# A change to a kernel

A Trainium2 kernel in Tile. Each change is traced through the code before it is run; then its result is given, and at the end why.

## The inputs

From the reference program:

~~~python
kernel_name = 'mk_hybrid_d2_jaxref_r8_a6b881'
~~~

The reference program's inputs, by name, type and shape:

~~~text
L0_attn_a_x: float32 [2, 1024, 128]
L0_attn_a_Wq: float32 [128, 128]
L0_attn_a_bq: float32 [128]
L0_attn_a_Wk: float32 [128, 128]
L0_attn_a_bk: float32 [128]
L0_attn_a_Wv: float32 [128, 128]
L0_attn_a_bv: float32 [128]
L0_attn_a_Wo: float32 [128, 128]
L0_attn_a_bo: float32 [128]
L0_attn_b_wqk: float32 [128, 128]
L0_attn_b_wov: float32 [128, 128]
L0_ffn_gate_w: float32 [8, 128]
L0_ffn_w1: float32 [8, 128, 128]
L0_ffn_b1: float32 [8, 128]
L0_ffn_w2: float32 [8, 128, 128]
L0_ffn_b2: float32 [8, 128]
L0_ffn_w3: float32 [8, 128, 128]
L0_ffn_b3: float32 [8, 128]
L0_ffn_sw1: float32 [256, 128]
L0_ffn_sw2: float32 [256, 128]
L0_ffn_sw3: float32 [128, 256]
L1_attn_a_Wq: float32 [128, 128]
L1_attn_a_bq: float32 [128]
L1_attn_a_Wk: float32 [128, 128]
L1_attn_a_bk: float32 [128]
L1_attn_a_Wv: float32 [128, 128]
L1_attn_a_bv: float32 [128]
L1_attn_a_Wo: float32 [128, 128]
L1_attn_a_bo: float32 [128]
L1_attn_a_pos_emb: float32 [1, 8, 125]
L1_attn_b_qA: float32 [4, 4, 4]
L1_attn_b_qS: float32 [4, 32, 32]
L1_attn_b_qb: float32 [128]
L1_attn_b_kA: float32 [4, 4, 4]
L1_attn_b_kS: float32 [4, 32, 32]
L1_attn_b_kb: float32 [128]
L1_attn_b_vA: float32 [4, 4, 4]
L1_attn_b_vS: float32 [4, 32, 32]
L1_attn_b_vb: float32 [128]
L1_attn_b_oA: float32 [4, 4, 4]
L1_attn_b_oS: float32 [4, 32, 32]
L1_attn_b_ob: float32 [128]
L1_attn_b_g1: float32 [128]
L1_attn_b_b1: float32 [128]
L1_attn_b_g2: float32 [128]
L1_attn_b_b2: float32 [128]
L1_ffn_Wqkv: float32 [6, 128, 3072]
L1_ffn_q_scale: float32 [6, 64]
L1_ffn_k_scale: float32 [6, 64]
L1_ffn_Wo: float32 [6, 1024, 128]
L1_ffn_ln_g: float32 [6, 128]
L1_ffn_ln_b: float32 [6, 128]
L1_ffn_W1: float32 [6, 128, 682]
L1_ffn_b1: float32 [6, 682]
L1_ffn_W2: float32 [6, 341, 128]
L1_ffn_b2: float32 [6, 128]
~~~

## The kernel

This version passes the check below. Parts that the changes do not touch are left out, as marked.

~~~python
import math
from contextlib import ExitStack
import numpy as np
import concourse.bass as bass
import concourse.tile as tile
from concourse import mybir
from concourse.bass import ds, ts
F32 = mybir.dt.float32
BF16 = mybir.dt.bfloat16
AF = mybir.ActivationFunctionType
ALU = mybir.AluOpType
AX = mybir.AxisListType
PSUM = bass.MemoryType.PSUM
P = 128
B, N, D = 2, 1024, 128
T = B * N
NBLK = T // 512
EPS = 1e-5
NEG = -1e30
HEADS, DH, WIN = 16, 8, 64
E = 8
DEPTH, LH, LD, LW = 6, 16, 64, 32
INNER = LH * LD
DI = int(D * 4 * 2 / 3)
QK_SCALE = 8.0
XW = N + 4
NT = N // P
EARLY = ("attn_a0", "ffn0", "attn_b0", "ffn0", "attn_a1")
LATE = ("ffn1", "attn_b1", "ffn1")
LN_EXP = "natural_log_exp_and_others"
FFN_ROWS = (P, P, DI - 2 * P)
class Net:
    def __init__(self, ctx, tc, t):
        self.tc, self.nc, self.t = tc, tc.nc, t
        self.cpool = ctx.enter_context(tc.tile_pool(name="const", bufs=1))
        self.small = ctx.enter_context(tc.tile_pool(name="small", bufs=4))
        self.lnp = ctx.enter_context(tc.tile_pool(name="lnp", bufs=2))
        self.xt = [self.cpool.tile([P, 512], F32, tag=f"xt{i}", name=f"xt{i}") for i in range(NBLK)]
        self.ident = self.load("ident", [P, P])
        self.eps = self.cpool.tile([P, 1], F32, tag="eps", name="eps")
        self.nc.gpsimd.memset(self.eps, EPS)
    def load(self, name, shape, pool=None, src=None, eng=None, tag=None):
        pool = pool or self.cpool
        w = pool.tile(shape, F32, tag=tag or name, name=f"{name}_sb")
        (eng or self.nc.sync).dma_start(w, self.t[name] if src is None else src)
        return w
    def load_rows(self, name, n, pool):
        return self.load(name, [P, n], pool, self.t[name].partition_broadcast(P))
    def load_early(self, pool):
        t = self.t
        def get(name):
            return self.load(name, list(t[name].shape), pool)
        self.w = {n: get(n) for n in ("a0", "a0_mask", "f0", "f0_sel", "b0", "b0_mask", "a1")}
        self.w["a0_bv"] = self.load_rows("a0_bv", D, pool)
        self.w["a1_rows"] = self.load_rows("a1_rows", 3 * D, pool)
    def read_x(self):
        nc = self.nc
        with self.tc.tile_pool(name="rx", bufs=2) as sb, self.tc.tile_pool(
            name="rxp", bufs=2, space=PSUM
        ) as ps:
            for b in range(NBLK):
                xn = sb.tile([P, 4, P], F32, tag="xn", name=f"xin{b}")
                nc.sync.dma_start(xn, self.t["x"][ts(b, 512), :].rearrange("(c p) d -> p c d", p=P))
                tp = ps.tile([P, 4, P], F32, tag="tp", name=f"xinp{b}")
                for c in range(4):
                    nc.tensor.transpose(tp[:, c, :], xn[:, c, :], self.ident)
                nc.scalar.copy(self.xt[b], tp.rearrange("p c d -> p (c d)"))
    def write_x(self):
        nc = self.nc
        with self.tc.tile_pool(name="wx", bufs=2) as sb, self.tc.tile_pool(
            name="wxp", bufs=2, space=PSUM
        ) as ps:
            for b in range(NBLK):
                tp = ps.tile([P, 4, P], F32, tag="tp", name=f"xoutp{b}")
                for c in range(4):
                    nc.tensor.transpose(tp[:, c, :], self.xt[b][:, ts(c, P)], self.ident)
                xn = sb.tile([P, 4, P], F32, tag="xn", name=f"xout{b}")
                nc.vector.tensor_copy(xn, tp)
                nc.sync.dma_start(self.t["out"][ts(b, 512), :].rearrange("(c p) d -> p c d", p=P), xn)
    def norm(self, src, dst, ps, key, gain=None, bias=None):
        self.norm_out(self.norm_in(src, ps, key), dst, ps, key, gain, bias)
    def norm_in(self, src, ps, key, tag="tp", by_exp=False):
        nc = self.nc
        tp = ps.tile([P, 4, P], F32, tag=tag, name=f"ln_in_{key}")
        for c in range(4):
            nc.tensor.transpose(tp[:, c, :], src[:, ts(c, P)], self.ident)
        st = self.small.tile([P, 4, 6], F32, tag="ln_st", name=f"ln_st_{key}")
        mv = self.small.tile([P, 4, 2], F32, tag="ln_mv", name=f"ln_mv_{key}")
# ... lines 89 to 91 left out
        rs = self.small.tile([P, 4], F32, tag="ln_rs", name=f"ln_rs_{key}")
# ... lines 93 to 98 left out
        xn = self.lnp.tile([P, 4, P], F32, tag="ln_xn", name=f"ln_xn_{key}")
# ... lines 100 to 104 left out
    def norm_out(self, xn, dst, ps, key, gain=None, bias=None, tag="tp"):
        nc = self.nc
        tq = ps.tile([P, 4, P], F32, tag=tag, name=f"ln_out_{key}")
        for c in range(4):
            nc.tensor.transpose(tq[:, c, :], xn[:, c, :], self.ident)
        flat = tq.rearrange("p c d -> p (c d)")
        if gain is None:
            nc.scalar.copy(dst, flat)
        else:
            nc.scalar.activation(dst, flat, AF.Identity, bias=bias, scale=gain)
    def to_psum(self, ps, tag, src, name, n=4):
        tp = ps.tile([P, 4, P], F32, tag=tag, name=name)
        for c in range(n):
            self.nc.tensor.transpose(tp[:, c, :], src(c), self.ident)
        return tp
    def attn_a0(self, key):
        nc, tc = self.nc, self.tc
        scale = 1.0 / math.sqrt(DH)
        with ExitStack() as ctx:
            wp = ctx.enter_context(tc.tile_pool(name="a0w", bufs=1))
            sb = ctx.enter_context(tc.tile_pool(name="a0s", bufs=2))
            ps = ctx.enter_context(tc.tile_pool(name="a0ps", bufs=2, space=PSUM))
            wp2 = ctx.enter_context(tc.tile_pool(name="a0av", bufs=1, space=PSUM))
# ... lines 128 to 133 left out
            def blk(b, k):
                return slice(WIN + 512 * k, WIN + 512 * (k + 1))
            xn, qT, kT, v = [], [], [], []
            for b in range(B):
                xn.append(wp.tile([P, WIN + N], F32, tag=f"xn{b}", name=f"a0xn{b}"))
                qT.append(wp.tile([P, 4, N], F32, tag=f"q{b}", name=f"a0q{b}"))
                kT.append(wp.tile([P, 4, WIN + N], F32, tag=f"k{b}", name=f"a0k{b}"))
                v.append(wp.tile([P, N // WIN, D], F32, tag=f"v{b}", name=f"a0v{b}"))
                nc.gpsimd.memset(xn[b][:, 0:WIN], 0.0)
                nc.gpsimd.memset(kT[b][:, :, 0:WIN], 0.0)
            for b in range(B):
                for k in range(2):
                    self.norm(self.xt[2 * b + k], xn[b][:, blk(b, k)], ps, f"{key}_{b}_{k}")
                    for g in range(4):
                        pq = ps.tile([P, 512], F32, tag="sc", name=f"a0pq{b}{k}{g}", bufs=4)
# ... lines 149 to 152 left out
                        pk = ps.tile([P, 512], F32, tag="sc", name=f"a0pk{b}{k}{g}", bufs=4)
# ... lines 154 to 157 left out
                    for c4 in range(2 * k, 2 * k + 2):
                        pv = ps.tile([P, 4, D], F32, tag="sc", name=f"a0pv{b}{c4}", bufs=4)
# ... lines 160 to 167 left out
            avs = [wp2.tile([P, 4, P], F32, tag=f"av{i}", name=f"a0av{i}") for i in range(2)]
            for av in avs:
                nc.vector.memset(av, 0.0)
            for b in range(B):
                for k in range(2):
                    oT = sb.tile([P, 4, 512], F32, tag="oT", name=f"a0oT{b}{k}")
                    for a in range(4 * k, 4 * k + 4):
                        self.chunk_attention(b, a, qT[b], kT[b], v[b], oT[:, :, ts(a - 4 * k, P)], avs[a % 2], mask, scale, sb, ps)
                    y = ps.tile([P, 512], F32, tag="tp", name=f"a0y{b}{k}")
# ... lines 177 to 180 left out
    def chunk_attention(self, b, a, qT, kT, v, oT, av, mask, scale, sb, ps):
        nc = self.nc
        pr = sb.tile([P, 16, P], F32, tag="pr", name=f"a0pr{b}{a}")
        mx = self.small.tile([P, 16], F32, tag="mx16", name=f"a0mx{b}{a}")
        scs = [ps.tile([P, 4, P], F32, tag="sc", name=f"a0sc{b}{a}{j}", bufs=4) for j in range(4)]
# ... lines 186 to 203 left out
        sm = self.small.tile([P, 16], F32, tag="sm16", name=f"a0sm{b}{a}")
        nc.vector.tensor_reduce(sm, pr, AX.X, ALU.add)
        nc.vector.reciprocal(sm, sm)
        nc.gpsimd.tensor_tensor(pr, pr, sm[:, :, None].to_broadcast([P, 16, P]), ALU.mult)
        pT = []
        for j in range(4):
            tp = self.to_psum(ps, "tp", lambda g: pr[:, 4 * j + g, :], f"a0tp{b}{a}{j}")
            t = sb.tile([P, 4, P], F32, tag="pT", name=f"a0pT{b}{a}{j}", bufs=6)
            nc.scalar.copy(t, tp)
            pT.append(t)
        for g in range(4):
            for c in range(2):
                for j in range(4):
                    nc.tensor.matmul(
                        av[ds(32 * j, DH), g, ts(c, WIN)], v[:, 2 * a + c, ts(4 * g + j, DH)],
                        pT[j][:, g, ts(c, WIN)], start=True, stop=True,
                    )
        nc.scalar.copy(oT, av)
    def ffn0(self, key):
        nc, tc = self.nc, self.tc
        NT = T // P
        with ExitStack() as ctx:
            cp = ctx.enter_context(tc.tile_pool(name=f"f0c_{key}", bufs=1))
            sb = ctx.enter_context(tc.tile_pool(name=f"f0s_{key}", bufs=3))
            ps = ctx.enter_context(tc.tile_pool(name=f"f0ps_{key}", bufs=4, space=PSUM))
# ... lines 229 to 237 left out
            lg = ps.tile([P, NT, E], F32, tag="m", name=f"lg_{key}")
            for k in range(NBLK):
                x = cp.tile([P, 512], F32, tag=f"xn{k}", name=f"f0xn_{key}_{k}")
# ... lines 241 to 244 left out
            def tl(name, shape=(P, NT, E)):
                return cp.tile(list(shape), F32, tag=name, name=f"{name}_{key}")
            def over_e(v):
                return v[:, :, None].to_broadcast([P, NT, E])
            s, m = tl("s"), tl("m", (P, NT))
            sel4 = tl("sel", (P, NT, 4, 32))
            nc.gpsimd.memset(sel4, 0.0)
            nc.vector.tensor_reduce(m, lg, AX.X, ALU.max)
            nc.vector.tensor_tensor(s, lg, over_e(m), ALU.subtract)
# ... lines 254 to 273 left out
            for k in range(NBLK):
                tp = ps.tile([P, 4, P], F32, tag="tp", name=f"f0ts_{key}_{k}")
# ... lines 276 to 279 left out
                sT = sb.tile([P, 512], F32, tag="sT", name=f"f0sT_{key}_{k}", bufs=2)
                nc.scalar.copy(sT, tp.rearrange("p c t -> p (c t)"))
                def bank(name, tag="m"):
                    return ps.tile([P, 512], F32, tag=tag, name=f"f0{name}_{key}_{k}")
                def mm(name, l, r):
                    out = bank(name)
                    nc.tensor.matmul(out, l, r, start=True, stop=True)
                    return out
                yz = bank("yz", "tp")
                for c in range(2):
                    p1 = mm(f"s1{c}", sw1[:, ts(c, P)], xn[k])
                    p2 = mm(f"s2{c}", sw2[:, ts(c, P)], xn[k])
                    g = sb.tile([P, 512], F32, tag="h", name=f"f0g_{key}_{k}_{c}")
# ... lines 293 to 296 left out
                for e4 in range(0, E, 4):
# ... lines 298 to 302 left out
                    for r in range(4):
                        x = sb.tile([P, 512], F32, tag="xe", name=f"f0x_{key}_{k}_{e4}_{r}", bufs=6)
                        nc.vector.tensor_tensor(x, pb[r], xn[k], ALU.mult)
                        xe.append(x)
                    for r2 in range(0, 4, 2):
# ... lines 308 to 313 left out
                        for r in range(2):
# ... lines 315 to 317 left out
                            h = sb.tile([P, 512], F32, tag="h", name=f"f0h_{key}_{k}_{e}")
                            nc.scalar.activation(h, ph, AF.Silu, bias=b1[:, e : e + 1])
                            x3 = sb.tile([P, 512], F32, tag="x3", name=f"f0x3_{key}_{k}_{e}")
# ... lines 321 to 324 left out
                            )
                            nc.gpsimd.tensor_tensor(self.xt[k], self.xt[k], x3, ALU.add)
    def attn_b0(self, key):
        nc, tc = self.nc, self.tc
        with ExitStack() as ctx:
            cp = ctx.enter_context(tc.tile_pool(name="b0c", bufs=1))
            sb = ctx.enter_context(tc.tile_pool(name="b0s", bufs=2))
            ps = ctx.enter_context(tc.tile_pool(name="b0ps", bufs=2, space=PSUM))
            wqk, wov = self.w["b0"][:, 0:D], self.w["b0"][:, D : 2 * D]
            causal = self.w["b0_mask"]
            xn = [cp.tile([P, N], F32, tag=f"xn{b}", name=f"b0xn{b}") for b in range(B)]
            qT = [cp.tile([P, N], F32, tag=f"q{b}", name=f"b0q{b}") for b in range(B)]
            xw = [cp.tile([P, N // P, D], F32, tag=f"xw{b}", name=f"b0xw{b}") for b in range(B)]
            for b in range(B):
                for k in range(2):
                    x = xn[b][:, ts(k, 512)]
                    self.norm(self.xt[2 * b + k], x, ps, f"{key}_{b}_{k}")
                    pq = ps.tile([P, 512], F32, tag="tp", name=f"b0pq{b}{k}")
                    nc.tensor.matmul(pq, wqk, x, start=True, stop=True)
                    nc.scalar.copy(qT[b][:, ts(k, 512)], pq)
                    pw = ps.tile([P, 4, D], F32, tag="tp", name=f"b0pw{b}{k}")
# ... lines 346 to 348 left out
            for b in range(B):
                for i in range(N // P):
                    n = P * (i + 1)
                    sc = ps.tile([P, N], F32, tag="sc", name=f"b0sc{b}{i}")
# ... lines 353 to 358 left out
                    mx = self.small.tile([P, 1], F32, tag="bmx", name=f"b0mx{b}{i}")
                    nc.vector.tensor_reduce(mx, sc[:, 0:n], AX.X, ALU.max, negate=True)
                    pr = sb.tile([P, N], F32, tag="pr", name=f"b0pr{b}{i}")
                    sm = self.small.tile([P, 1], F32, tag="bsm", name=f"b0sm{b}{i}")
                    nc.scalar.activation(pr[:, 0:n], sc[:, 0:n], AF.Exp, bias=mx, accum_out=sm)
                    nc.vector.reciprocal(sm, sm)
                    y = ps.tile([P, D], F32, tag="y", name=f"b0y{b}{i}", bufs=1)
                    for c in range(0, i + 1, 4):
                        m = min(4, i + 1 - c)
                        tp = self.to_psum(ps, "tp", lambda j: pr[:, ts(c + j, P)], f"b0tp{b}{i}{c}", m)
                        pT = sb.tile([P, 4, P], F32, tag="pT", name=f"b0pT{b}{i}{c}", bufs=3)
# ... lines 370 to 374 left out
                    o = sb.tile([P, D], F32, tag="o", name=f"b0o{b}{i}")
                    nc.vector.tensor_scalar(o, y, sm, None, ALU.mult)
                    tp = ps.tile([P, 4, P], F32, tag="tp", name=f"b0to{b}{i}")
# ... lines 378 to 380 left out
    def pair_dots(self, sb, qkv, key):
        nc = self.nc
        dots = sb.tile([P, 2, 2, P], F32, tag="dots", name=f"dots_{key}", bufs=1)
        for s in range(2):
            for t in range(2):
                pd = sb.tile([P, 8, P], F32, tag="pd", name=f"pd_{key}_{s}{t}")
                nc.gpsimd.tensor_tensor(
                    pd, qkv[:, ts(s, 8), 0:D], qkv[:, ts(t, 8), D : 2 * D], ALU.mult
                )
# ... lines 390 to 393 left out
    def pair_mix(self, sb, qkv, weight, key):
        nc = self.nc
        out = sb.tile([P, 16, D], F32, tag="mix", name=f"mix_{key}", bufs=1)
        def split(x):
            return x.rearrange("p c (h d) -> p c h d", d=DH)
        for s in range(2):
            part = sb.tile([P, 8, D], F32, tag="pd", name=f"part_{key}_{s}")
            dst = out[:, ts(s, 8), :]
            for t, (eng, to) in enumerate(((nc.vector, dst), (nc.gpsimd, part))):
                wt = weight(s, t).rearrange("p (c h) -> p c h", h=HEADS)
                eng.tensor_tensor(
# ... lines 405 to 409 left out
    def attn_a1(self, key):
        nc, tc = self.nc, self.tc
        scale = 1.0 / DH**0.5
        with ExitStack() as ctx:
            cp = ctx.enter_context(tc.tile_pool(name="a1c", bufs=1))
            sb = ctx.enter_context(tc.tile_pool(name="a1s", bufs=2))
            ps = ctx.enter_context(tc.tile_pool(name="a1ps", bufs=2, space=PSUM))
            w, rows = self.w["a1"], self.w["a1_rows"]
            wqkv, wo, bq, bo = w[:, 0:384], w[:, 384:512], w[:, 512:513], w[:, 513:514]
            emb, heads = w[:, 514:517], w[:, 517:533]
            pe = cp.tile([P, 3, HEADS], F32, tag="pe", name="a1pe")
            nc.gpsimd.tensor_tensor(
                pe, emb[:, :, None].to_broadcast([P, 3, HEADS]),
                heads[:, None, :].to_broadcast([P, 3, HEADS]), ALU.mult,
            )
            qkv = cp.tile([P, 16, 3 * D], F32, tag="qkv", name="a1qkv")
            li = cp.tile([P, 3, 16, HEADS], F32, tag="li", name="a1li")
            for k in range(NBLK):
                x = sb.tile([P, 512], F32, tag="xn", name=f"a1xn{k}")
                self.norm(self.xt[k], x, ps, f"{key}_{k}")
                pq = ps.tile([P, 512], F32, tag="pj", name=f"a1pq{k}", bufs=3)
                nc.tensor.matmul(pq, wqkv[:, 0:D], x, start=True, stop=True)
                qT = sb.tile([P, 512], F32, tag="qT", name=f"a1qT{k}")
                nc.scalar.activation(qT, pq, AF.Identity, bias=bq)
                pl = ps.tile([P, 4, 3, HEADS], F32, tag="pj", name=f"a1pl{k}", bufs=3)
# ... lines 435 to 437 left out
                for c in range(4):
                    pj = ps.tile([P, 3 * D], F32, tag="pj", name=f"a1pj{k}{c}", bufs=3)
                    nc.tensor.matmul(pj, x[:, ts(c, P)], wqkv, start=True, stop=True)
                    nc.vector.tensor_tensor(qkv[:, 4 * k + c, :], pj, rows, ALU.add)
            dots = self.pair_dots(sb, qkv, key)
            def tl(name, n=2):
                return cp.tile([P, n, P], F32, tag=name, name=f"a1{name}")
            gate = cp.tile([P, 2, 2, P], F32, tag="gate", name="a1gate")
# ... lines 446 to 462 left out
            pr = cp.tile([P, 2, 2, P], F32, tag="pr", name="a1pr")
# ... lines 464 to 466 left out
            for k in range(NBLK):
                tp = self.to_psum(ps, "tp", lambda c: mix[:, 4 * k + c, :], f"a1to{k}")
                oT = sb.tile([P, 512], F32, tag="qT", name=f"a1oT{k}")
                nc.scalar.copy(oT, tp.rearrange("p c t -> p (c t)"))
                y = ps.tile([P, 512], F32, tag="pj", name=f"a1y{k}", bufs=3)
                nc.tensor.matmul(y, wo, oT, start=True, stop=True)
                nc.vector.scalar_tensor_tensor(self.xt[k], y, bo, self.xt[k], ALU.add, ALU.add)
    def attn_b1(self, key):
# ... lines 475 to 478 left out
        with ExitStack() as ctx:
            cp = ctx.enter_context(tc.tile_pool(name="b1c", bufs=1))
            sb = ctx.enter_context(tc.tile_pool(name="b1s", bufs=2))
            ps = ctx.enter_context(tc.tile_pool(name="b1ps", bufs=2, space=PSUM))
# ... lines 483 to 486 left out
            w = cp.tile([P, 4, 4, 32], F32, tag="w", name="b1w")
            for n in range(4):
                to = w if n == 0 else sb.tile([P, 4, 4, 32], F32, tag="wn", name=f"b1w{n}")
                nc.gpsimd.tensor_tensor(
                    to, fa[:, :, n, :, None].to_broadcast([P, 4, 4, 32]),
                    fs[:, :, n, None, :].to_broadcast([P, 4, 4, 32]), ALU.mult,
                )
                if n:
                    nc.gpsimd.tensor_tensor(w, w, to, ALU.add)
            wf = w.rearrange("p m j l -> p (m j l)")
            qn = []
            qkv = cp.tile([P, 16, 3 * D], F32, tag="qkv", name="b1qkv")
            for k in range(NBLK):
                x = sb.tile([P, 512], F32, tag="xn", name=f"b1xn{k}")
                self.norm(self.xt[k], x, ps, f"{key}_{k}")
                xq = cp.tile([P, 512], F32, tag=f"qn{k}", name=f"b1qn{k}")
                self.norm(x, xq, ps, f"{key}_{k}q", col[:, 0:1], col[:, 1:2])
                qn.append(xq)
                for c in range(4):
                    pj = ps.tile([P, 3 * D], F32, tag="pj", name=f"b1pj{k}{c}", bufs=3)
                    nc.tensor.matmul(pj[:, 0:D], xq[:, ts(c, P)], wf[:, 0:D], start=True, stop=True)
                    nc.tensor.matmul(
                        pj[:, D : 3 * D], x[:, ts(c, P)], wf[:, D : 3 * D], start=True, stop=True
                    )
                    nc.vector.tensor_tensor(qkv[:, 4 * k + c, :], pj, rows, ALU.add)
            qk = qkv[:, :, 0 : 2 * D]
            nc.scalar.activation(qk, qk, AF.Relu)
            dots = self.pair_dots(sb, qkv, key)
            for s in range(2):
                for t in range(2):
                    both = float(sn[s]) * float(sn[t]) + float(cs[s]) * float(cs[t])
                    nc.vector.tensor_scalar_mul(dots[:, s, t, :], dots[:, s, t, :], both)
            z = cp.tile([P, 2, P], F32, tag="z", name="b1z")
            nc.vector.tensor_tensor(z, dots[:, :, 0, :], dots[:, :, 1, :], ALU.add)
            nc.vector.tensor_scalar_max(z, z, 1e-6)
            nc.vector.reciprocal(z, z)
            for t in range(2):
                nc.vector.tensor_tensor(dots[:, :, t, :], dots[:, :, t, :], z, ALU.mult)
            mix = self.pair_mix(sb, qkv, lambda s, t: dots[:, s, t, :], key)
            for k in range(NBLK):
                tp = self.to_psum(ps, "tp", lambda c: mix[:, 4 * k + c, :], f"b1to{k}")
                nc.vector.tensor_tensor(qn[k], tp.rearrange("p c t -> p (c t)"), qn[k], ALU.add)
                o = sb.tile([P, 512], F32, tag="xn", name=f"b1o{k}")
                self.norm(qn[k], o, ps, f"{key}_{k}o", col[:, 2:3], col[:, 3:4])
                y = ps.tile([P, 512], F32, tag="pj", name=f"b1y{k}", bufs=3)
                nc.tensor.matmul(y, wf[:, 3 * D : 4 * D], o, start=True, stop=True)
                nc.vector.scalar_tensor_tensor(o, y, col[:, 4:5], o, ALU.add, ALU.add)
                nc.gpsimd.tensor_tensor(self.xt[k], self.xt[k], o, ALU.add)
    def ffn1(self, key):
        with ExitStack() as ctx:
            Layers(ctx, self, key).run()
class Layers:
    def __init__(self, ctx, net, key):
        self.net, self.nc, self.tc, self.t, self.key = net, net.nc, net.tc, net.t, key
        self.small, self.ident = net.small, net.ident
        nc = self.nc
        def pool(name, bufs, **kw):
            return ctx.enter_context(self.tc.tile_pool(name=f"{name}_{key}", bufs=bufs, **kw))
        cp = pool("f1c", 1)
        self.wp = pool("f1w", 2)
        self.qp = pool("f1q", 2)
        self.sp = pool("f1s", 2)
        self.hp = pool("f1h", 2)
        self.ps = pool("f1ps", 2, space=PSUM)
        self.pj = pool("f1pj", 4, space=PSUM)
        self.cols = net.load("f1_cols", [P, DEPTH, 9], cp)
        mask = net.load("band", [P, 2, 64], cp)
        self.wide = cp.tile([P, 2, 512], BF16, tag="wide", name=f"wide_{key}")
        nc.vector.tensor_copy(
            self.wide.rearrange("p n (h k) -> p n h k", k=64),
            mask[:, :, None, :].to_broadcast([P, 2, 8, 64]),
        )
        self.identb = cp.tile([P, 32], BF16, tag="identb", name=f"identb_{key}")
        nc.gpsimd.memset(self.identb, 0.0)
        for r in range(2):
            rows = slice(64 * r, 64 * r + 32)
            nc.vector.tensor_copy(self.identb[rows, :], self.ident[rows, rows])
        self.least = cp.tile([P, 2], F32, tag="least", name=f"least_{key}")
        nc.gpsimd.memset(self.least[:, 0:1], 1e-24)
        nc.gpsimd.memset(self.least[:, 1:2], -1e-24)
        self.x = [
            [cp.tile([P, XW], F32, tag=f"x{b}{n}", name=f"x_{key}_{b}{n}") for n in range(2)]
            for b in range(B)
        ]
        for b in range(B):
            for x in self.x[b]:
                nc.gpsimd.memset(x[64:128, 0:1], 0.0)
        self.w = {}
        self.rot = {}
        self.st = {}
    def run(self):
        nc, net = self.nc, self.net
        self.load_layer(0)
        self.load_ffn(0)
        for b in range(B):
            for k in range(2):
                src = self.hp.tile([P, 512], F32, tag="fxn", name=f"xn_{self.key}_{b}_{k}")
                net.norm(net.xt[2 * b + k], src, self.ps, f"{self.key}_{b}_{k}")
                x = self.x[b][0]
                nc.vector.tensor_copy(x[0:64, ts(k, 512)], src[0:64, :])
                nc.vector.tensor_copy(x[64:128, ds(1 + 512 * k, 512)], src[64:128, :])
        EngineType = mybir.EngineType
        with self.tc.manual_schedule(
            engines={EngineType.PE, EngineType.Activation, EngineType.DVE, EngineType.Pool}
        ):
            nc.scalar.preload_act_table_set(LN_EXP)
            self.turns()
        for b in range(B):
            for k in range(2):
                dst = net.xt[2 * b + k]
                for lo, col in ((0, 0), (64, 1)):
                    rows = slice(lo, lo + 64)
                    nc.vector.tensor_tensor(
                        dst[rows, :], dst[rows, :], self.x[b][0][rows, ds(col + 512 * k, 512)], ALU.add
                    )
    def turns(self):
        last = DEPTH * B * NT
        for n in range(-2, last + 6):
            def do(stage, m, *args):
                if 0 <= m < last:
                    stage(m, *args)
            do(self.outputs, n - 1)
            do(self.scores, n)
            do(self.front, n + 2, 0, 0)
            do(self.project_v, n + 1, 0)
            do(self.features, n - 1, 0)
            do(self.front, n + 2, 0, 1)
            do(self.features, n - 1, 1)
            do(self.exps, n)
            do(self.project_v, n + 1, 1)
            do(self.rotate, n + 2, 0)
            do(self.heads, n + 1, 0, 0)
            do(self.front, n + 2, 1, 0)
            do(self.sums, n)
            do(self.heads, n + 1, 0, 1)
            do(self.project_out, n - 1)
            do(self.probabilities, n, 0)
            for part in range(5):
                m = n - 5 - part
                if m % 4 == 0:
                    do(self.gated, m, part)
            do(self.probabilities, n, 1)
            do(self.front, n + 2, 1, 1)
            do(self.heads, n + 1, 1, 0)
            do(self.rotate, n + 2, 1)
            do(self.heads, n + 1, 1, 1)
            do(self.norms, n + 2)
    def load_layer(self, i):
        nc, t, key = self.nc, self.t, self.key
        w = {}
        w["qkv"] = self.wp.tile([P, 3 * INNER], F32, tag="wqkv", name=f"wqkv_{key}_{i}")
        for c in range(3):
            nc.sync.dma_start(w["qkv"][:, ts(c, INNER)], t["Wqkv"][i, :, ts(c, INNER)])
        w["qks"] = self.wp.tile([P, 4 * LD], F32, tag="qks", name=f"qks_{key}_{i}")
        nc.sync.dma_start(w["qks"], t["qk_scale"][i : i + 1, :].partition_broadcast(P))
        w["o"] = self.wp.tile([P, 8, D], F32, tag="wo", name=f"wo_{key}_{i}")
        nc.sync.dma_start(w["o"], t["Wo"][i].rearrange("(c p) e -> p c e", p=P))
        self.w[i] = w
    def load_ffn(self, i):
        nc, t, key, w = self.nc, self.t, self.key, self.w[i]
        w["1"] = self.wp.tile([P, 2 * DI], F32, tag="w1", name=f"w1_{key}_{i}", bufs=1)
        nc.sync.dma_start(w["1"], t["W1"][i])
        w["2"] = self.wp.tile([P, 3, D], F32, tag="w2", name=f"w2_{key}_{i}", bufs=1)
        nc.sync.dma_start(w["2"][:, 0:2, :], t["W2"][i, 0:256, :].rearrange("(c p) e -> p c e", p=P))
        nc.sync.dma_start(w["2"][0 : DI - 256, 2, :], t["W2"][i, 256:DI, :])
    def load_rotary(self, i, half):
        nc = self.nc
        rot = self.wp.tile([P, 4, 4 * LD], F32, tag=f"rot{half}", name=f"rot_{self.key}_{i}_{half}", bufs=1)
        nc.sync.dma_start(rot, self.t["rotary"][:, ts(half, 4), :])
        nc.gpsimd.tensor_tensor(
            rot, rot, self.w[i]["qks"][:, None, :].to_broadcast([P, 4, 4 * LD]), ALU.mult
        )
        self.rot[i, half] = rot
    @staticmethod
    def place(m):
        return m // (B * NT), m // NT % B, m % NT
    def name(self, m):
        return "{}_{}_{}_{}".format(self.key, *self.place(m))
    def front(self, m, s, u):
        nc, qp = self.nc, self.qp
        i, b, a = self.place(m)
        key, half = self.name(m), [P, LH, LD // 2]
        if (s, u) == (0, 0):
            if a % 4 == 0 and b == 0:
                self.load_rotary(i, a // 4)
            st = self.st[m] = {"r": []}
            st["ss"] = self.small.tile([P, 32], F32, tag="ss", name=f"ss_{key}")
        st = self.st[m]
        if u == 0:
            for n in ("sq", "t1", "t2"):
                st[n] = qp.tile([P, 2, LH, LD // 2], F32, tag=n, name=f"{n}_{key}_{s}")
        sq, t1, t2 = st["sq"], st["t1"], st["t2"]
        tabs = self.rot[i, a // 4][:, a % 4, :].rearrange("p (k s d) -> p k s d", k=2, d=LD)[:, :, s, :]
        pj = self.pj.tile(half, F32, tag="pj", name=f"pj_{key}_{s}_{u}")
        nc.tensor.matmul(
            pj.rearrange("p h d -> p (h d)"), self.x[b][0][:, ts(a, P)],
            self.w[i]["qkv"][:, ds(INNER * s + 512 * u, 512)], start=True, stop=True,
        )
        nc.scalar.activation(sq[:, u], pj, AF.Square)
        for k, to in ((0, t1[:, u]), (1, t2[:, 1 - u])):
            w = u if k == 0 else 1 - u
            nc.vector.tensor_tensor(
                to, pj, tabs[:, k, None, ts(w, LD // 2)].to_broadcast(half), ALU.mult
            )
    def rotate(self, m, s):
        nc, st, key = self.nc, self.st[m], self.name(m)
        sq = st["sq"]
        nc.gpsimd.tensor_tensor(sq[:, 0], sq[:, 0], sq[:, 1], ALU.add)
        nc.vector.tensor_reduce(st["ss"][:, ts(s, LH)], sq[:, 0], AX.X, ALU.add)
        r = self.qp.tile([P, LH, 2, LD // 2], F32, tag="raw", name=f"raw_{key}_{s}", bufs=4)
        nc.gpsimd.tensor_tensor(r.rearrange("p h u d -> p u h d"), st["t1"], st["t2"], ALU.add)
        st["r"].append(r.rearrange("p h u d -> p h (u d)"))
    def norms(self, m):
        nc, st = self.nc, self.st[m]
        rn = self.small.tile([P, 32], F32, tag="rn", name=f"rn_{self.name(m)}")
        nc.scalar.activation(rn, st["ss"], AF.Relu, bias=self.least[:, 1:2])
        nc.scalar.activation(rn, rn, AF.Ln, bias=self.least[:, 0:1])
        nc.scalar.activation(rn, rn, AF.Exp, scale=-0.5)
        for s, r in enumerate(st["r"]):
            nc.gpsimd.tensor_tensor(
                r, r, rn[:, ts(s, LH), None].to_broadcast([P, LH, LD]), ALU.mult
            )
    def heads(self, m, s, c):
        nc, qp = self.nc, self.qp
        key, st = self.name(m), self.st[m]
        a = self.place(m)[2]
        if (s, c) == (0, 0):
            st["q"] = qp.tile([P, 8, P], F32, tag="qT", name=f"qT_{key}")
            if a == 0:
                st["k"] = qp.tile([P, 8, LW + P], F32, tag="kT", name=f"kT_{key}")
                nc.gpsimd.memset(st["k"][:, :, 0:LW], 0.0)
        flat = st["r"][s].rearrange("p h d -> p (h d)")
        tp = self.ps.tile([P, 4, P], F32, tag="tp", name=f"tqk_{key}_{s}_{c}")
        for j in range(4):
            nc.tensor.transpose(tp[:, j, :], flat[:, ts(4 * c + j, P)], self.ident)
        to = st["q"][:, ts(c, 4), :] if s == 0 else st["k"][:, ts(c, 4), LW:]
        nc.scalar.copy(to, tp)
        if (s, c) == (1, 1) and a < NT - 1:
            nxt = self.st[m + 1]["k"] = qp.tile([P, 8, LW + P], F32, tag="kT", name=f"kT_{self.name(m + 1)}")
            nc.gpsimd.tensor_copy(nxt[:, :, 0:LW], st["k"][:, :, P : P + LW])
    def project_v(self, m, r):
        nc, qp = self.nc, self.qp
        i, b, a = self.place(m)
        key, st = self.name(m), self.st[m]
        if r == 0:
            st["v"] = qp.tile([P, 2, 512], F32, tag="v", name=f"v_{key}")
        v = st["v"]
        pj = self.pj.tile([P, 512], F32, tag="pj", name=f"pv_{key}_{r}")
        nc.tensor.matmul(
            pj, self.x[b][0][:, ts(a, P)],
            self.w[i]["qkv"][:, ds(2 * INNER + 512 * r, 512)], start=True, stop=True,
        )
        nc.scalar.copy(v[:, r, :], pj)
        if r == 0:
            return
        w = st["vw"] = qp.tile([P, 4, 512], F32, tag="vw", name=f"vw_{key}")
        for r in range(2):
            for c in range(4):
                nc.sync.dma_start(w[ds(64 * r + 32, 32), c, :], v[ts(c, 32), r, :])
                to = w[ds(64 * r, 32), c, :]
                if c:
                    nc.sync.dma_start(to, v[ts(c - 1, 32), r, :])
                elif a == 0:
                    nc.gpsimd.memset(to, 0.0)
                else:
                    nc.sync.dma_start(to, self.st[m - 1]["v"][96:128, r, :])
    def scores(self, m):
        nc = self.nc
        key, st = self.name(m), self.st[m]
        pr = st["p"] = self.sp.tile([P, 2, 8, 64], F32, tag="pr", name=f"pr_{key}", bufs=1)
        mx = self.small.tile([P, 2, 8], F32, tag="mx", name=f"mx_{key}")
        sc = [self.ps.tile([P, 8, 64], F32, tag="big", name=f"sc_{key}_{j}") for j in range(2)]
        first = self.place(m)[2] == 0
        for c in range(4):
            for j in range(2):
                rows = slice(64 * j, 64 * j + 64)
                nc.tensor.matmul(
                    sc[j][ts(c, 32)].rearrange("p h k -> p (h k)"), self.identb[rows, :],
                    self.wide[rows, 1 if first and c == 0 else 0, :], start=True, stop=False,
                )
        for hp in range(8):
            for c in range(4):
                for j in range(2):
                    rows = slice(64 * j, 64 * j + 64)
                    nc.tensor.matmul(
                        sc[j][ts(c, 32), hp, :], st["q"][rows, hp, ts(c, 32)],
                        st["k"][rows, hp, ds(32 * c, 64)], start=False, stop=(hp == 7),
                    )
        for j in range(2):
            nc.vector.tensor_reduce(mx[:, j], sc[j], AX.X, ALU.max)
            nc.vector.tensor_tensor(
                pr[:, j], sc[j], mx[:, j, :, None].to_broadcast([P, 8, 64]), ALU.subtract
            )
    def exps(self, m):
        for j in range(2):
            p = self.st[m]["p"][:, j]
            self.nc.scalar.activation(p, p, AF.Exp, scale=QK_SCALE)
    def sums(self, m):
        nc, key = self.nc, self.name(m)
        sm = self.small.tile([P, 16], F32, tag="sm", name=f"sm_{key}")
        nc.vector.tensor_reduce(sm, self.st[m]["p"].rearrange("p j h k -> p (j h) k"), AX.X, ALU.add)
        inv = self.st[m]["inv"] = self.small.tile([P, 2, 4, 2], F32, tag="inv", name=f"inv_{key}")
        nc.vector.reciprocal(inv, sm.rearrange("p (j q r) -> p r q j", j=2, r=2))
    def probabilities(self, m, j):
        nc = self.nc
        key, st = self.name(m), self.st[m]
        if j == 0:
            st["pT"] = []
        tp = self.ps.tile([P, 4, P], F32, tag="tp", name=f"tpr_{key}_{j}")
        for q in range(4):
            nc.tensor.transpose(
                tp[:, q, :], st["p"][:, j, 2 * q : 2 * q + 2, :].rearrange("p r k -> p (r k)"), self.ident
            )
        pt = self.sp.tile([P, 4, P], F32, tag="pT", name=f"pT_{key}_{j}", bufs=4)
        nc.scalar.copy(pt, tp)
        st["pT"].append(pt)
    def outputs(self, m):
        nc = self.nc
        key, st = self.name(m), self.st[m]
        av = [self.pj.tile([P, 4, 2, LD], F32, tag="pj", name=f"av_{key}_{r}") for r in range(2)]
        for q in range(4):
            for j in range(2):
                for c in range(4):
                    for r in range(2):
                        rows = slice(64 * r, 64 * r + 64)
                        nc.tensor.matmul(
                            av[r][ts(c, 32), q, j, :], st["pT"][j][rows, q, ts(c, 32)],
                            st["vw"][rows, c, ts(2 * q + j, LD)], start=True, stop=True,
                        )
        st["on"] = self.sp.tile([P, 2, 4, 2, LD], F32, tag="on", name=f"on_{key}", bufs=1)
        for r in range(2):
            nc.vector.tensor_tensor(
                st["on"][:, r], av[r],
                st["inv"][:, r, :, :, None].to_broadcast([P, 4, 2, LD]), ALU.mult,
            )
    def features(self, m, r):
        nc, key, st = self.nc, self.name(m), self.st[m]
        if r == 0:
            st["o"] = self.qp.tile([P, 8, P], F32, tag="outT", name=f"outT_{key}")
        out = st["o"].rearrange("p (q r) t -> p r q t", r=2)
        tp = self.ps.tile([P, 4, P], F32, tag="tp", name=f"to_{key}_{r}")
        for q in range(4):
            nc.tensor.transpose(
                tp[:, q, :], st["on"][:, r, q].rearrange("p j d -> p (j d)"), self.ident
            )
        nc.scalar.copy(out[:, r], tp)
    def add_to(self, dst, src, y, t0, n, bias=None):
        nc = self.nc
        for lo, col in ((0, t0), (64, 1 + t0)):
            rows = slice(lo, lo + 64)
            if bias is None:
                nc.vector.tensor_tensor(dst[rows, ds(col, n)], y[rows, :], src[rows, ds(col, n)], ALU.add)
            else:
                nc.vector.scalar_tensor_tensor(
                    dst[rows, ds(col, n)], y[rows, :], bias[rows, :], src[rows, ds(col, n)],
                    ALU.add, ALU.add,
                )
    def project_out(self, m):
        i, b, a = self.place(m)
        st = self.st[m]
        y = self.pj.tile([P, 512], F32, tag="pj", name=f"y_{self.name(m)}")
        for c in range(8):
            self.nc.tensor.matmul(
                y[:, 0:P], self.w[i]["o"][:, c, :], st["o"][:, c, :], start=(c == 0), stop=(c == 7)
            )
        self.add_to(self.x[b][1], self.x[b][0], y[:, 0:P], P * a, P)
        if m % (B * NT) == NT:
            self.next_layer(i + 1)
        self.st.pop(m - 2, None)
    def next_layer(self, i):
        if i < DEPTH:
            self.load_layer(i)
    def gated(self, m, part):
        nc, net, hp, ps = self.nc, self.net, self.hp, self.pj
        i, b, a = self.place(m)
        key, st = self.name(m), self.st.setdefault(("f", m), {})
        x0, x1 = self.x[b]
        col, w1, w2 = self.cols[:, i, :], self.w[i].get("1"), self.w[i].get("2")
        rows = list(enumerate(FFN_ROWS))
        if part == 0:
            st["n"] = net.norm_in(x1[:, ds(P * a, 512)], ps, f"f{key}", tag="pj", by_exp=True)
        if part == 1:
            st["x"] = hp.tile([P, 512], F32, tag="fxn", name=f"fxn_{key}")
            net.norm_out(st["n"], st["x"], ps, f"f{key}", col[:, 6:7], col[:, 7:8], tag="pj")
        if part == 2:
            h = st["h"] = hp.tile([P, 3, 512], F32, tag="fh", name=f"fh_{key}", bufs=1)
            for c, n in rows:
                pg = ps.tile([P, 512], F32, tag="pj", name=f"fg_{key}_{c}")
                nc.tensor.matmul(pg[0:n], w1[:, ds(DI + P * c, n)], st["x"], start=True, stop=True)
                nc.scalar.activation(h[0:n, c, :], pg[0:n], AF.Gelu, bias=col[0:n, 3 + c : 4 + c])
            nc.scalar.preload_act_table_set(LN_EXP)
        if part == 3:
            for c, n in rows:
                h = st["h"][0:n, c, :]
                pa = ps.tile([P, 512], F32, tag="pj", name=f"fa_{key}_{c}")
                nc.tensor.matmul(pa[0:n], w1[:, ds(P * c, n)], st["x"], start=True, stop=True)
                nc.vector.scalar_tensor_tensor(h, pa[0:n], col[0:n, c : c + 1], h, ALU.add, ALU.mult)
        if part == 4:
            y = ps.tile([P, 512], F32, tag="pj", name=f"fy_{key}")
            for c, n in rows:
                nc.tensor.matmul(y, w2[0:n, c, :], st["h"][0:n, c, :], start=(c == 0), stop=(c == 2))
            self.add_to(x0, x1, y, P * a, 512, col[:, 8:9])
            del self.st["f", m]
            if (b, a) == (B - 1, NT - 4) and i < DEPTH - 1:
                self.load_ffn(i + 1)
def network(tc, t):
    with ExitStack() as ctx:
        net = Net(ctx, tc, t)
        net.read_x()
        with tc.tile_pool(name="early", bufs=1) as pool:
            net.load_early(pool)
            for n, name in enumerate(EARLY):
                getattr(net, name)(f"e{n}")
        for n, name in enumerate(LATE):
            getattr(net, name)(f"l{n}")
        net.write_x()
def _rotary():
    f = np.float32
    half = np.arange(0, LD, 2, dtype=f)
    inv_freq = f(1.0) / np.power(f(10000.0), half / f(LD))
    pos = np.arange(N, dtype=f)
    freqs = pos[:, None] * inv_freq[None, :]
    freqs = np.concatenate([freqs, freqs], -1)
    base = (half + f(0.4 * LD)) / f(1.4 * LD)
    power = (pos - f(N // 2)) / f(LW // 2)
    scale = np.power(base[None, :], power[:, None])
    scale = np.concatenate([scale, scale], -1)
    cos, sin = np.cos(freqs), np.sin(freqs)
    sin[:, : LD // 2] *= -1
    inv = f(1.0) / scale
    tab = np.stack([cos * scale, cos * inv, sin * scale, sin * inv], 1).reshape(N // P, P, 4 * LD)
    return np.ascontiguousarray(tab.transpose(1, 0, 2)).astype(f)
def _band():
    q, k = np.arange(P)[:, None] % 32, np.arange(64)[None, :]
    ok = (k <= q + LW) & (k >= q)
    m = np.zeros((P, 2, 64), np.float32)
    m[:, 0] = np.where(ok, 0.0, NEG)
    m[:, 1] = m[:, 0]
    m[:, 1] = np.where(ok & (k >= LW), 0.0, NEG)
    return m
def _constants():
    return {
        "ident": np.eye(P, dtype=np.float32),
        "rotary": _rotary(),
        "band": _band(),
        "a0_mask": np.where(
            (np.arange(P)[:, None] < WIN) & (np.arange(P)[None, :] < WIN), NEG, 0.0
        ).astype(np.float32),
        "b0_mask": np.where(np.arange(P)[None, :] > np.arange(P)[:, None], NEG, 0.0).astype(np.float32),
    }
def _columns(v, width=P):
    v = np.asarray(v)
    out = np.zeros((-(-v.size // width) * width,), v.dtype)
    out[: v.size] = v
    return out.reshape(-1, width).T
def _layout(a):
    f = np.float32
    t = {"x": a["L0_attn_a_x"].reshape(T, D)}
    def spread(v):
        out = np.zeros((4, 4, 32) + v.shape[1:], f)
        out[:, :, :DH] = v.reshape((4, 4, DH) + v.shape[1:])
        return out.reshape((4, P) + v.shape[1:])
# ... lines 949 to 959 left out
    desc = np.tile(np.arange(E, 0, -1, dtype=f), (P, 1))
# ... lines 961 to 970 left out
    n = "L1_attn_a_"
    heads = np.repeat(np.eye(HEADS, dtype=f), DH, axis=0)
    t["a1"] = np.concatenate(
        [a[n + w] for w in ("Wq", "Wk", "Wv", "Wo")]
        + [_columns(a[n + "bq"]), _columns(a[n + "bo"])]
        + [np.tile(a[n + "pos_emb"][0, :, 0:3], (HEADS, 1)), heads],
# ... lines 977 to 981 left out
    t["b1_s"] = np.stack([np.tile(a[n + m + "S"].transpose(1, 0, 2), (4, 1, 1)) for m in "qkvo"], 1)
# ... lines 983 to 986 left out
    w = a["L1_ffn_Wqkv"]
    wv = w[:, :, 2 * INNER :].reshape(DEPTH, D, LH // 4, 2, 2 * LD).transpose(0, 1, 3, 2, 4)
    wqk = w[:, :, : 2 * INNER].reshape(DEPTH, D, 2, LH, 2, LD // 2).transpose(0, 1, 2, 4, 3, 5)
    t["Wqkv"] = np.concatenate(
        [wqk.reshape(DEPTH, D, 2 * INNER), wv.reshape(DEPTH, D, INNER)], 2
    )
    qs, ks = a["L1_ffn_q_scale"], a["L1_ffn_k_scale"]
    roll = lambda v: np.roll(v, LD // 2, axis=-1)
    t["qk_scale"] = np.concatenate([qs, ks, roll(qs), roll(ks)], -1)
    b1 = a["L1_ffn_b1"]
# ... lines 997 to 1010 left out
def kernel(**inputs):
# ... lines 1012 to 1016 left out
    t = {
        k: nc.dram_tensor(f"in_{k}", v.shape, mybir.dt.from_np(v.dtype), kind="ExternalInput").ap()
        for k, v in arrays.items()
    }
    t["out"] = nc.dram_tensor("out", (T, D), F32, kind="ExternalOutput").ap()
# ... lines 1022 to 1026 left out
~~~

## The check

Each version is built for the chip and then run in the instruction-level simulator with its race detector on. The run must end, and the outputs must be finite and agree with the reference within bounds. A version can fail by a data race, a semaphore race, a deadlock, NaN or inf, wrong values, a read of memory that it has not written, or a refusal by the build. The simulator fills memory that was never written with NaN and refuses most reads of bytes that still belong to an earlier tile. Tile gives a tile its slot at its first write; tiles of one tag take their slots in the order in which the code first writes them, while other ready work may be reordered; a deadlock over slots is found when the kernel is built.

## Change 1, to the kernel above

~~~diff
--- before.py
+++ after.py
@@ -605,31 +605,31 @@
             def do(stage, m, *args):
                 if 0 <= m < last:
                     stage(m, *args)
+            do(self.scores, n)
+            do(self.features, n - 2, 1)
+            do(self.front, n + 2, 0, 0)
+            do(self.heads, n + 1, 0, 0)
+            do(self.project_out, n - 2)
+            do(self.front, n + 2, 0, 1)
+            do(self.heads, n + 1, 0, 1)
+            do(self.exps, n)
+            do(self.front, n + 2, 1, 0)
+            do(self.rotate, n + 2, 0)
+            do(self.project_v, n, 0)
             do(self.outputs, n - 1)
-            do(self.scores, n)
-            do(self.front, n + 2, 0, 0)
-            do(self.project_v, n + 1, 0)
-            do(self.features, n - 1, 0)
-            do(self.front, n + 2, 0, 1)
-            do(self.features, n - 1, 1)
-            do(self.exps, n)
-            do(self.project_v, n + 1, 1)
-            do(self.rotate, n + 2, 0)
-            do(self.heads, n + 1, 0, 0)
-            do(self.front, n + 2, 1, 0)
+            do(self.heads, n + 1, 1, 0)
+            do(self.project_v, n, 1)
+            do(self.probabilities, n, 0)
             do(self.sums, n)
-            do(self.heads, n + 1, 0, 1)
-            do(self.project_out, n - 1)
-            do(self.probabilities, n, 0)
             for part in range(5):
                 m = n - 5 - part
                 if m % 4 == 0:
                     do(self.gated, m, part)
+            do(self.heads, n + 1, 1, 1)
+            do(self.front, n + 2, 1, 1)
             do(self.probabilities, n, 1)
-            do(self.front, n + 2, 1, 1)
-            do(self.heads, n + 1, 1, 0)
+            do(self.features, n - 1, 0)
             do(self.rotate, n + 2, 1)
-            do(self.heads, n + 1, 1, 1)
             do(self.norms, n + 2)
     def load_layer(self, i):
         nc, t, key = self.nc, self.t, self.key
@@ -674,8 +674,8 @@
         st = self.st[m]
         if u == 0:
             for n in ("sq", "t1", "t2"):
-                st[n] = qp.tile([P, 2, LH, LD // 2], F32, tag=n, name=f"{n}_{key}_{s}")
-        sq, t1, t2 = st["sq"], st["t1"], st["t2"]
+                st[n, s] = qp.tile([P, 2, LH, LD // 2], F32, tag=n, name=f"{n}_{key}_{s}")
+        sq, t1, t2 = (st[n, s] for n in ("sq", "t1", "t2"))
         tabs = self.rot[i, a // 4][:, a % 4, :].rearrange("p (k s d) -> p k s d", k=2, d=LD)[:, :, s, :]
         pj = self.pj.tile(half, F32, tag="pj", name=f"pj_{key}_{s}_{u}")
         nc.tensor.matmul(
@@ -690,11 +690,11 @@
             )
     def rotate(self, m, s):
         nc, st, key = self.nc, self.st[m], self.name(m)
-        sq = st["sq"]
+        sq = st["sq", s]
         nc.gpsimd.tensor_tensor(sq[:, 0], sq[:, 0], sq[:, 1], ALU.add)
         nc.vector.tensor_reduce(st["ss"][:, ts(s, LH)], sq[:, 0], AX.X, ALU.add)
         r = self.qp.tile([P, LH, 2, LD // 2], F32, tag="raw", name=f"raw_{key}_{s}", bufs=4)
-        nc.gpsimd.tensor_tensor(r.rearrange("p h u d -> p u h d"), st["t1"], st["t2"], ALU.add)
+        nc.gpsimd.tensor_tensor(r.rearrange("p h u d -> p u h d"), st["t1", s], st["t2", s], ALU.add)
         st["r"].append(r.rearrange("p h u d -> p h (u d)"))
     def norms(self, m):
         nc, st = self.nc, self.st[m]
@@ -803,7 +803,7 @@
     def outputs(self, m):
         nc = self.nc
         key, st = self.name(m), self.st[m]
-        av = [self.pj.tile([P, 4, 2, LD], F32, tag="pj", name=f"av_{key}_{r}") for r in range(2)]
+        av = [self.ps.tile([P, 4, 2, LD], F32, tag="big", name=f"av_{key}_{r}") for r in range(2)]
         for q in range(4):
             for j in range(2):
                 for c in range(4):
~~~

### Trace

1. Hunks.
- `turns`: stages reordered. `project_v` moves from n+1 to n, `features(.,1)` and `project_out` from n-1 to n-2, `outputs(n-1)` to mid-turn, `front(n+2,1,0)` ahead of `rotate(n+2,0)`, `probabilities(n,0)` ahead of `sums(n)`. Touches tags pj, tp, big, v, vw, on, outT, pr, pT, inv, x0/x1, weights.
- `front`, `rotate`: sq, t1, t2 keyed by s; tags and 2 slots unchanged.
- `outputs`: `av` moves from `pj` (4 slots) to `ps` tag "big" (2 slots).

2. PSUM space. `av` is 4·2·64·4 = 2048 bytes per partition; `sc` is 8·64·4 = 2048. Tag big stays at 2 banks; tp 2 + big 2 + pj 4 = 8. The two `av` tiles are live together, so row groups r=0,1 write different banks.

3. Can "big" deadlock? Order: sc(n)×2, av(n-1)×2, sc(n+1)×2. sc(n) is last read by the subtract inside `scores(n)`, before `outputs(n-1)`. av(n-1) is last read by the multiplies into `on(n-1)`. `on` has one slot, and on(n-2) is last read by `features(n-2,1)`, second in turn n. All releases come earlier in program order.

4. Other slots.
- sq/t1/t2: s=0 and s=1 of tile n+2 are both live, 2 slots; both are released by the rotates of turn n.
- raw (4): raw(n+1,0), raw(n+1,1), raw(n+2,0), raw(n+2,1) at most.
- qT (2): q(n) read at the start of turn n, q(n+1) written after.
- kT (2): for a==0 k(n+1) is allocated after `scores(n)`; `nxt` k(n+2) takes the slot of k(n).
- v (2): v(n) and v(n-1). vw (2): vw(n) written after `outputs(n-1)` has read vw(n-1).
- pr (1): last read by `probabilities(n,1)`, before `scores(n+1)`. `sums` only reads `p`, so swapping it with `probabilities(n,0)` changes no value.
- outT (2): o(n-1) is allocated late in turn n; o(n-2) was consumed earlier that turn.
- tp and pj tiles are consumed inside their stage. inv(n-1) and both pT(n-1) come from turn n-1.
No cycle appears.

5. Dictionary entries. `project_out(n-2)` pops `st[n-4]`; the oldest entry used is st[n-2]. `project_v(n,1)` reads `st[n-1]["v"]`, present. `heads(n+1,1,1)` writes `st[n+2]`, created by `front(n+2,0,0)` that turn. The range ends at last+5 = 101, covering `project_out(95)` at turn 97 and gated(92, part 4) at n = 92+5+4 = 101.

6. Does `gated` part 0 read x1 before it is written? It runs at turn m+5 and reads `x1[:, ds(P * a, 512)]`. `project_out(m+3)` runs at turn m+5, fifth in the turn, ahead of the gated loop. For m=0: turn 5 runs project_out(3), then gated(0,0). Rows 64:128 are shifted by one column, so column 128a comes from tile a-1 or from the memset of column 0. Written in time.

7. Does part 4 overwrite x0 too early? `add_to(x0, x1, ...)` at turn m+9 writes rows 0:64 at columns 128a..128a+511, and rows 64:128 at columns 128a+1..128a+512. Column 128(a+4) of rows 64:128 is the first column of tile m+4's read `self.x[b][0][:, ts(a, P)]`. For a=0 the readers of tile m+4 are `front` at turn m+2 and `project_v` at turn m+4, both before m+9. `project_out(m+4)` reads rows 64:128 from column 513, at turn m+6. Old values are read as needed.

8. Does the next layer see the new x0? Tiles per layer: B·NT = 16. Group m=4 (b=0, a=4) is written at turn 13; its next reader is front(20) at turn 18. Group m=12 is written at turn 21; front(28) is at turn 26. Group 0 at turn 9, front(16) at turn 14; group 8 at turn 17, front(24) at turn 22. x1 is rewritten by project_out(m+16) at turn m+18, after part 4 at m+9. All ordered.

9. Weight loading. `next_layer(i + 1)` fires in `project_out(m)` when `m % 16 == 8`: now turn 10 for layer 1. The first use, `front(16,0,0)` with `load_rotary(1,0)`, is turn 14, so `self.w[1]` exists. Layer 2 loads at turn 26 into layer 0's slots. Layer 0's wqkv was last read by `project_v(15)` at turn 15, wo by `project_out(15)` at turn 17. Free by then. `load_ffn(1)` at gated(12,4), turn 21; the first use of w1 in layer 1 is gated(16,2) at turn 23. That stage did not move.

10. Rotary, one slot per half. rot0 of layer 1 loads at front(16,0,0), turn 14; layer 0's rot0 was last read by front(11,1,1), turn 9. rot1 loads at turn 18, last old read at turn 13. Clear.

11. Activation tables. Part 2 runs Gelu and then `preload_act_table_set(LN_EXP)` inside the same stage, so exps and norms anywhere in the turn follow a preload. Unaffected by the reorder.

12. Written-bits in "big". `av` matmuls use `start=True, stop=True`, each overwriting its own 32 partitions × 64 columns; 4 c × 4 q × 2 j cover the whole tile. sc(n+1) follows in the same banks: the mask matmul with `start=True` writes all 512 columns of quadrant c, then `start=False` matmuls accumulate. The Trainium skill's page "PSUM — Partial Sum Buffer" states that a first matmul clears bits only on the quadrants it writes, so c+1 leaves c alone, and stale bits from av are cleared first.

13. Ordering on TensorE. sc[j] (row group j) reuses a bank last written by av[r], possibly from another row group. Between them stands the VectorE read of av, which waits on the av matmuls, and the slot's release waits on that read. The reverse handover passes through the subtract. A new neighbour pair, mask matmuls after `probabilities`/`front` of the previous turn, writes different banks.

14. SBUF. No pool, shape or bufs count changes. The vw DMAs in `project_v(n,1)` are on the sync queue, outside the manual engine set, and wait on v(n) and on `outputs(n-2)`, both earlier in program order. The body of `norm_in` is partly left out and is not changed.

15. Weighing. No slot cycle, no read ahead of its write and no early overwrite was found. The riskiest new access is gated part 0 reading x1 in the same turn that tile m+3 is written; `do(self.project_out, n - 2)` standing above the gated loop closes it. The shared "big" tag is closed by `do(self.features, n - 2, 1)` preceding `do(self.outputs, n - 1)`. The version is expected to pass.

Verdict before the run: it passes the check (chance of passing: 85 in 100).

### Result

The version passed the check. It also gave the right result on a Trainium2 chip.

## Why change 1 passed

A near version read memory that it had not written, or went out of bounds:

~~~text
RuntimeError: Attempt to read data for sbuf tensor sq_l0_0_0_0_1_5046 (id: 631) accessed memory that's potentially conflicting with
  - a1xn2_4648 (line 428, 
~~~

From that version to this one:

~~~diff
--- before.py
+++ after.py
@@ -675,6 +675,6 @@
         if u == 0:
             for n in ("sq", "t1", "t2"):
-                st[n] = qp.tile([P, 2, LH, LD // 2], F32, tag=n, name=f"{n}_{key}_{s}")
-        sq, t1, t2 = st["sq"], st["t1"], st["t2"]
+                st[n, s] = qp.tile([P, 2, LH, LD // 2], F32, tag=n, name=f"{n}_{key}_{s}")
+        sq, t1, t2 = (st[n, s] for n in ("sq", "t1", "t2"))
         tabs = self.rot[i, a // 4][:, a % 4, :].rearrange("p (k s d) -> p k s d", k=2, d=LD)[:, :, s, :]
         pj = self.pj.tile(half, F32, tag="pj", name=f"pj_{key}_{s}_{u}")
@@ -691,9 +691,9 @@
     def rotate(self, m, s):
         nc, st, key = self.nc, self.st[m], self.name(m)
-        sq = st["sq"]
+        sq = st["sq", s]
         nc.gpsimd.tensor_tensor(sq[:, 0], sq[:, 0], sq[:, 1], ALU.add)
         nc.vector.tensor_reduce(st["ss"][:, ts(s, LH)], sq[:, 0], AX.X, ALU.add)
         r = self.qp.tile([P, LH, 2, LD // 2], F32, tag="raw", name=f"raw_{key}_{s}", bufs=4)
-        nc.gpsimd.tensor_tensor(r.rearrange("p h u d -> p u h d"), st["t1"], st["t2"], ALU.add)
+        nc.gpsimd.tensor_tensor(r.rearrange("p h u d -> p u h d"), st["t1", s], st["t2", s], ALU.add)
         st["r"].append(r.rearrange("p h u d -> p h (u d)"))
     def norms(self, m):
~~~

The tightest place is the pair of sq/t1/t2 sets. The new order puts `do(self.front, n + 2, 1, 0)` ahead of `do(self.rotate, n + 2, 0)`, so both sets of tile n+2 exist when the first rotate is traced. The rule comes from the code: `self.st[m]` is a Python dictionary read at trace time, and a key returns the tile stored last. `st[n, s] = qp.tile(...)` with `st["sq", s]`, `st["t1", s]`, `st["t2", s]` gives each rotate its own set. The 2 slots of `qp` hold both sets.

The near version kept `st[n]`. `front(m, 1, 0)` replaced the s=0 tiles, and `rotate(m, 0)` ran `tensor_tensor(sq[:, 0], sq[:, 0], sq[:, 1], ALU.add)` on the s=1 tile. By then only `sq[:, 0]` was written; `sq[:, 1]` is written by `front(m, 1, 1)` later in the turn. The message names `sq_l0_0_0_0_1`: layer 0, batch 0, tile 0, s=1, whose bytes still belonged to `a1xn2` from `attn_a1`. It does not name the instruction; that add is the only printed line that reads `sq[:, 1]`. On a chip the q norms and rotation would come from k data and stale bytes (not run).

The original kernel used the unkeyed names safely because `rotate(n + 2, 0)` stood before `front(n + 2, 1, 0)`.

The trace in hindsight. Step 4 came closest: it saw both sq/t1/t2 sets live and counted 2 slots, and step 1 noted the keying by s. The trace never stated that the keying is what keeps `rotate(n + 2, 0)` off the half-written s=1 tile, and step 15 named the x1 read in `gated` as the riskiest access instead. Step 13 names the wrong neighbour: the last TensorE work before the mask matmuls is the transposes of `features(n - 1, 0)`, which stand after `front` and `probabilities`; they write a "tp" tile, so the conclusion about different banks holds. Step 11 rested on unprinted behaviour of `preload_act_table_set`, and step 14 on the partly left-out `norm_in`. The pass through the build and the simulator settles the slot orders of steps 3, 4, 9 and 10; the chip run gave the right result with `av` in tag "big".

To carry over. When a reorder moves a stage that stores tiles in a Python dictionary ahead of a stage that reads them, check which tile each key holds at the point of the read and which parts of that tile have been written by then.
